# A change to a kernel

A Trainium2 kernel in raw Bass. Each change is traced through the code before it is run; then its result is given, and at the end why.

## The inputs

From the reference program:

~~~python
kernel_name = 'mk_macaron_d1_jaxref_r8_beb9ea'
_drawn_inputs = setup_inputs
def setup_inputs(seed: int=0):
    np.random.seed(seed)
    _w = jnp.asarray
    def _L0_attn_setup():
        import jax, jax.numpy as jnp
        import numpy as np
        D_MODEL = 128
        N_HEAD = 16
        HEAD_DIM = D_MODEL // N_HEAD
        EPS = 1e-06
        B, T = (4, 128)
        def _eml(x, agg, eps=EPS):
            return jnp.log(jnp.abs(x) + eps) - jnp.log(agg + eps)
        def _split_heads(t):
            b, s, _ = t.shape
            return t.reshape(b, s, N_HEAD, HEAD_DIM).transpose(0, 2, 1, 3)
        key = jax.random.key(seed)
        k0, k1, k2, k3 = jax.random.split(key, 4)
        x = jax.random.normal(k0, (B, T, D_MODEL), dtype=jnp.float32)
        bound = 0.1 / np.sqrt(D_MODEL)
        w_qkv = jax.random.uniform(k1, (3 * D_MODEL, D_MODEL), jnp.float32, -bound, bound)
        w_ky = jax.random.uniform(k2, (D_MODEL, D_MODEL), jnp.float32, -bound, bound)
        w_proj = jax.random.uniform(k3, (D_MODEL, D_MODEL), jnp.float32, -bound, bound)
        return {'x': x, 'w_qkv': w_qkv, 'w_ky': w_ky, 'w_proj': w_proj}
    _L0_attn_in = _L0_attn_setup()
    def _L0_ffn_setup():
        import jax, jax.numpy as jnp
        import numpy as np
        S, N, D, F, E = (256, 8, 128, 512, 8)
        STD = 0.02
        key = jax.random.key(seed)
        ks = jax.random.split(key, 5)
        x = jax.random.normal(ks[0], (S, N, D), dtype=jnp.float32)
        Wg = jax.random.normal(ks[1], (E, D), dtype=jnp.float32) * STD
        W1 = jax.random.normal(ks[2], (E, F, D), dtype=jnp.float32) * STD
        b1 = jnp.zeros((E, F), dtype=jnp.float32)
        W2 = jax.random.normal(ks[3], (E, D, F), dtype=jnp.float32) * STD
        b2 = jnp.zeros((E, D), dtype=jnp.float32)
        return {'x': x, 'Wg': Wg, 'W1': W1, 'b1': b1, 'W2': W2, 'b2': b2}
    _L0_ffn_in = _L0_ffn_setup()
    _d = {'L0_attn_x': _L0_attn_in['x'], 'L0_attn_w_qkv': _L0_attn_in['w_qkv'], 'L0_attn_w_ky': _L0_attn_in['w_ky'], 'L0_attn_w_proj': _L0_attn_in['w_proj'], 'L0_ffn_Wg': _L0_ffn_in['Wg'], 'L0_ffn_W1': _L0_ffn_in['W1'], 'L0_ffn_b1': _L0_ffn_in['b1'], 'L0_ffn_W2': _L0_ffn_in['W2'], 'L0_ffn_b2': _L0_ffn_in['b2']}
    _x0 = _d['L0_attn_x']
    _d['L0_attn_x'] = jax.random.normal(jax.random.fold_in(jax.random.key(seed), 1), (4, 512, 128), dtype=_x0.dtype)
    del _x0
    return _d
def setup_inputs(seed=0):
    import zlib
    import numpy as np
    out = dict(_drawn_inputs(seed))
    spreads = {'L0_ffn_b1': (0.0, 0.8), 'L0_ffn_b2': (0.0, 0.457)}
    factors = {'L0_attn_w_qkv': 8.0,
     'L0_attn_w_ky': 8.0,
     'L0_attn_w_proj': 8.0,
     'L0_ffn_Wg': 2.965,
     'L0_ffn_W1': 5.925,
     'L0_ffn_W2': 5.367}
    for name, (base, spread) in spreads.items():
        noise = np.random.default_rng([zlib.crc32(name.encode()), seed]).standard_normal(out[name].shape)
        drawn = base * np.exp(spread * noise) if base else spread * noise
        out[name] = jnp.asarray(drawn.astype(out[name].dtype))
    for name, factor in factors.items():
        out[name] = (out[name] * factor).astype(out[name].dtype)
    return out
~~~

## The kernel

This version passes the check below. Parts that the changes do not touch are left out, as marked.

~~~python
import numpy as np
import concourse.bass as bass
from concourse import mybir
from contextlib import ExitStack
P = 128
NT = 16
NB, TB = 4, 4
SEQ = TB * P
E, F = 8, 512
# ... lines 10 to 15 stand in the diff
TERMS = 3
Q_TERMS = (0, 0, 1, 1, 0, 2)
K_TERMS = (0, 1, 0, 1, 2, 0)
KROWS = HD * len(Q_TERMS)
# ... lines 20 to 25 left out
STEPS = NB * HP
LAG = HP + 4
# ... lines 28 to 32 left out
QUAD = 32
PJ_BANK = (0, 4)
QV_BANK = (2, 6)
WEIGH_TILES = (0, 1, 3, 2)
AO_K, AO_COL = 4, 256
# ... lines 38 to 40 left out
GROUPS = -(-NS // 4)
# ... lines 42 to 46 left out
N_AT = LAG + HP + 1
T_AT = N_AT + 1
P_AT = T_AT + 1
X_AT = P_AT + 1
TAIL = STEPS - LAG
# ... lines 52 to 58 stand in the diff
    e = v - 3 if v < TAIL + 3 else v - 4
    return e if e % 2 == 0 and 0 <= e < STEPS and (e < TAIL) == (v < TAIL + 3) else None
def left(v):
    return sum(leaving(u) is not None for u in range(v))
def build(nc, x_in, wattn_in, wg_in, w1_in, w2_in, b2_in, out):
    f32, bf16, u32, i32 = mybir.dt.float32, mybir.dt.bfloat16, mybir.dt.uint32, mybir.dt.int32
    ALU, ACT, AX = mybir.AluOpType, mybir.ActivationFunctionType, mybir.AxisListType.X
    ds = bass.ds
    ctx = ExitStack()
    with ctx:
        def sb(name, shape, dt=f32):
            return ctx.enter_context(nc.sbuf_tensor(name, shape, dt))
        def sem(name):
            return ctx.enter_context(nc.semaphore(name))
        X = sb("X", [P, NT, P])
# ... lines 74 to 81 left out
        AOT = R1[:, 5888:6400]
        AO = R1[:, 6400:6976].rearrange("p (i h c) -> p i h c", i=TB, h=H)
        NUM = R1[:, 6976:7488].rearrange("p (i h c) -> p i h c", i=TB, h=H)
        OT = R1[:, 7488:8000]
        QREM = OT
        stats = R1[:, 8000:8096].rearrange("p (n s) -> p n s", n=NT)
# ... lines 88 to 95 stand in the diff
        stacks = R3[:, :].bitcast(bf16).rearrange("p (s q n) -> p s q n", s=3, q=HP)
# ... lines 97 to 102 stand in the diff
        BL = R3[0:E, 12544:12672]
        BR = R3[0:E, 12672:12800]
        BT = R3[0:E, 13824:14016].bitcast(bf16).rearrange("p (t n) -> p t n", t=TERMS)
        XT = R3[:, 14784:15808].rearrange("p (r n) -> p r n", r=2)
        T3 = R3[:, 16384:24576]
        sh = T3[:, 0:128].rearrange("p (n e) -> p n e", n=NT)
        ex = T3[:, 128:256].rearrange("p (n e) -> p n e", n=NT)
        cand = T3[:, 256:384].rearrange("p (n e) -> p n e", n=NT)
        posm = T3[:, 384:512].rearrange("p (n e) -> p n e", n=NT)
        ntc = T3[:, 512:640].rearrange("p (e j) -> p e j", e=E)
        bsm = T3[:, 640:704].rearrange("p (e j) -> p e j", e=E)
        mapm = T3[:, 704:704 + NS * E].rearrange("p (s e) -> p s e", s=NS)
        rt = sb("rt", [P, 6, TB * H])
        mx, cmin, ssum, posf = (T3[:, 896 + 16 * k:912 + 16 * k] for k in range(4))
# ... lines 117 to 122 stand in the diff
        QPS = sb("QPS", [P, 2, HP, SEQ], bf16)
        QB = QPS[:, :, :, :].rearrange("p r q n -> p (r q n)")[:, 0:2 * TERMS * 2 * SEQ]\
            .rearrange("p (r t n) -> p r t n", r=2, t=TERMS)
        SP3 = (R2B[:, 0], R2B[:, 1], R2B[:, 2], QB[:, 0], QB[:, 1], R2B[:, 0])
        CL3 = sb("CL3", [P, 2, SEQ])
# ... lines 128 to 130 left out
        WG = sb("WG", [P, E])
        ident = sb("ident", [P, P])
        tri = sb("tri", [P, P])
        ones = sb("ones", [P, P])
        MA = sb("MA", [P, SEQ])
        MB = sb("MB", [P, 5 * P], i32)
# ... lines 137 to 142 stand in the diff
        seen = sb("seen", [P, TB])
        agg = sb("agg", [P, TB, 2, STEPS])
        ck = sb("ck", [P, 2, TB, H])
        coef = sb("coef", [P, NT])
# ... lines 147 to 153 stand in the diff
        s_wg = sem("gate_weights_loaded")
        s_wa = sem("attn_weights_loaded")
        s_w1 = [sem(f"w1_ring_{k}_loaded") for k in range(RING)]
        s_w2 = sem("w2_loaded")
        s_b = sem("biases_loaded")
        s_bt = sem("bias_terms_ready")
# ... lines 160 to 166 stand in the diff
        s_var = sem("variance_ready")
        s_std = sem("std_ready")
        s_xn = sem("xn_ready")
        s_tp = sem("xnt_transposed")
        s_xnt = sem("xnt_copied")
        s_sc = sem("scores_ready")
        s_sh = sem("shifted_scores")
        s_ex = sem("exp_scores")
        s_oh = sem("onehot_ready")
        s_rk = sem("ranks_ready")
        s_pos = sem("positions_ready")
        s_sct = sem("rows_scattered")
        s_xs = [[sem(f"slots_{r}_{g}_loaded") for g in range(GROUPS)] for r in range(2)]
# ... lines 180 to 186 left out
        s_yg = [sem(f"y_{b}_gathered") for b in range(NB)]
# ... lines 188 to 197 left out
        s_pa = sem("ly_ready")
# ... lines 199 to 208 left out
        s_abs = sem("abs_done")
        s_ln = sem("ln_done")
        s_av = sem("av_done")
        s_aot = sem("av_out_of_psum")
        s_aotp = sem("av_transposed")
        s_ao = sem("av_copied")
# ... lines 215 to 249 left out
        def spread(a, axis, n):
            shape = list(a.shape)
            shape[axis] = n
            return a.broadcast_to(shape)
        def ckf(b):
            return ck[:, b % 2, :, :].rearrange("p i h -> p (i h)")
# ... lines 256 to 261 stand in the diff
                sp.dma_start(X[:, b * TB:(b + 1) * TB, :],
                             x_in[b * SEQ:(b + 1) * SEQ, :].rearrange("(n p) d -> p n d", p=P))\
# ... lines 264 to 271 stand in the diff
            sp.dma_start(bs_d.rearrange("t (e n) -> e t n", e=E), BT).then_inc(s_bd, 16)
            sp.wait_ge(s_bd, 16)
            sp.dma_start(BS, bs_d).then_inc(s_bs, 16)
            def load_w1(r, s, k, first):
                e = sp.value_load(emap[0:1, s:s + 1] if first else emap[0:1, ds(s, 1)],
                                  min_val=0, max_val=E - 1)
                if not first:
                    sp.wait_ge(s_h, s + (r * NS - RING + 1))
                sp.dma_start(W1[:, k, :], w1_in[ds(e, 1), :, :].rearrange("o p n -> p (o n)"))\
                    .then_inc(s_w1[k], 16)
            def store_y(r, s):
# ... lines 283 to 297 stand in the diff
                        store_y(r, g * RING + k)
                done = (NS // RING - 1) * RING
                for k in range(NS % RING):
                    load_w1(r, done + RING + k, k, False)
                for s in range(done, NS):
                    store_y(r, s)
            slots(0)
            for u, (which, w) in enumerate(UNITS):
                if u == 2:
                    sp.wait_ge(s_xr, NT)
                dst = (QS, YS, KS)[which]
                for term, ready in enumerate((s_hi, s_mid, s_lo)):
                    sp.wait_ge(ready, 2 * (u + 1))
# ... lines 311 to 315 left out
            sp.wait_ge(s_stk[3], STACK_DMAS)
            sp.wait_ge(s_stk[4], STACK_DMAS)
            for b in range(NB):
                if b >= 2:
                    sp.wait_ge(s_pb, 6 * HP * (b - 1))
                for term, ready in enumerate((s_qhi, s_qmid, s_qlo)):
                    sp.wait_ge(ready, b + 1)
# ... lines 323 to 326 left out
            sp.wait_ge(s_pb, 6 * STEPS)
            sp.dma_start(BS, bs_d).then_inc(s_bs, 16)
            sp.wait_ge(s_pr, NB)
            sp.dma_start(W2, w2_in).then_inc(s_w2, 16)
            slots(1)
            for b in range(NB):
                sp.wait_ge(s_xr, NT + NB + TB * (b + 1))
                sp.dma_start(out[b * SEQ:(b + 1) * SEQ, :].rearrange("(n p) d -> p n d", p=P),
                             X[:, b * TB:(b + 1) * TB, :]).then_inc(s_out, 16)
# ... lines 336 to 342 stand in the diff
            pool.memset(utri[:, :], 1.0).then_inc(s_c0, 1)
            pool.memset(onesb[:, :], 1.0).then_inc(s_c0, 1)
            pool.memset(MA[:, :], CLIP).then_inc(s_c0, 1)
            pool.memset(MB[:, :], -1).then_inc(s_c0, 1)
# ... lines 347 to 358 stand in the diff
                               base=0, pattern=[[1, P]], channel_multiplier=-1).then_inc(s_c, 1)
            pool.affine_select(out=utri[:, :], in_=utri[:, :], compare_op=ALU.is_gt, fill=0.0,
                               base=0, pattern=[[1, P]], channel_multiplier=-1).then_inc(s_c, 1)
            pool.affine_select(out=MA[:, SEQ - P:SEQ], in_=MA[:, SEQ - P:SEQ], compare_op=ALU.is_ge,
                               fill=MASKED, base=0, pattern=[[-1, P]], channel_multiplier=1)\
                .then_inc(s_c, 1)
            for at in (0, P):
                pool.affine_select(out=MB[:, at:at + P], in_=MB[:, at:at + P], compare_op=ALU.is_ge,
                                   fill=0, base=0, pattern=[[1, P]], channel_multiplier=-1)\
# ... lines 368 to 379 stand in the diff
                    pool.indirect_dma_start(YG[:, n, :], None, ys_d,
                                            bass.IndirectOffsetOnAxis(posi[:, n:n + 1], 0))\
# ... lines 382 to 392 left out
            def link(ins):
                done[0] += 1
                ins.then_inc(s_pool, 1)
                pool.wait_ge(s_pool, done[0])
            def agg_sums(b):
                pool.wait_ge(s_e, 2 * TB * HP * (b + 1))
# ... lines 399 to 401 left out
                pool.tensor_scalar(by_pair[1], a, 3 * EPS, None, ALU.add).then_inc(s_apre, 1)
# ... lines 403 to 421 left out
            def key_counts(b):
# ... lines 423 to 429 left out
                pool.tensor_scalar(den, den, EPS, None, ALU.add).then_inc(s_dpre, 1)
            def scaled_q_terms(b):
# ... lines 432 to 436 left out
                pool.tensor_tensor(QP3[:, 2, :], QREM, QP3[:, 1, :], ALU.subtract).then_inc(s_qlo, 1)
            def normalise(b):
# ... lines 439 to 441 left out
                pool.wait_ge(s_ao, HP * (b + 1))
                link(pool.tensor_tensor(numf, numf, aof[:, :, 0:HD], ALU.add))
                pool.wait_ge(s_drec, b + 1)
                pool.tensor_tensor(numf, numf, spread(rt[:, 5, :].rearrange("p (n o) -> p n o", o=1),
                                                      2, HD), ALU.mult).then_inc(s_num, 1)
            for s in range(END_STEP):
                for b in range(NB):
# ... lines 449 to 455 left out
                        query_part(b)
                    if at == V_AT:
# ... lines 458 to 463 stand in the diff
        def _(act):
            def tables(number):
                act.add_instruction(mybir.InstLoadActFuncSet(
                    name=nc.get_next_instruction_name(), act_func_set_id=number,
                    engine=mybir.EngineType.Activation, ins=[], outs=[]))
            def deviations(part):
                _, b0, b1 = LN_PARTS[part]
                act.wait_ge(s_var, part + 1)
                act.activation(lnt[:, 1, b0 * TB:b1 * TB], lnt[:, 0, b0 * TB:b1 * TB], ACT.Sqrt)\
                    .then_inc(s_std, 1)
            def copy_xnt(k, b0, b1, xnt):
                for g in range(b0, b1):
                    act.wait_ge(s_tp, NB * k + g + 1)
                    act.activation(xnt[:, g * SEQ:(g + 1) * SEQ], PS[:, g % 2, :], ACT.Copy)\
                        .then_inc(s_xnt, 1)
            def gelu(r, s, k):
                act.wait_ge(s_up, s + (r * NS + 1))
                for c in range(FC):
                    if c == 0 and (not isinstance(s, int) or s >= 2):
                        act.wait_ge(s_dn, s + (r * NS - 1))
                    last = act.activation(HT[:, k % 2, c * P:(c + 1) * P],
                                          PS[:, k % 2, c * P:(c + 1) * P], ACT.Gelu,
# ... lines 486 to 492 stand in the diff
                with act.Fori(1, NS // RING) as g:
                    for k in range(RING):
                        gelu(r, g * RING + k, k)
                for s in range(NS // RING * RING, NS):
# ... lines 497 to 532 left out
            def after(s):
# ... lines 534 to 539 left out
                for b in range(NB):
                    if s == b * HP + T_AT + late(b):
                        act.wait_ge(s_ot, b + 1)
                        act.wait_ge(s_qlo, min(b + 2, NB))
                        act.activation(OT, PS[:, 7, :], ACT.Copy).then_inc(s_otc, 1)
# ... lines 545 to 553 left out
            def second_pass(v):
                act.wait_ge(s_abs, 6 * v + 6)
                wb = weights(v)
                for w in ([wb] if wb is not None else [head_weights(v, par) for par in range(2)]):
                    last = act.activation(w, w, ACT.Ln, bias=1.0, scale=1.0)
                last.then_inc(s_ln, 1)
            def av_out(v):
                act.wait_ge(s_av, TB * (v // 2 + 1))
                if v:
                    act.wait_ge(s_aotp, v // 2)
                act.activation(AOT, PS[:, av_bank(v), :], ACT.Copy).then_inc(s_aot, 1)
            tables(EXP_AND_LN)
            for s in range(END_STEP):
# ... lines 567 to 569 left out
                if s < STEPS:
                    first_pass(s, range(TB))
                if v >= TAIL + 3 and leaving(v + 1) is not None:
                    av_out(leaving(v + 1))
                if 0 <= v < STEPS:
                    second_pass(v)
                after(s)
                if s == LN_EARLY:
                    deviations(4)
            copy_xnt(2, 0, 2, XNT1)
            deviations(5)
            copy_xnt(2, 2, 4, XNT1)
            ffn(1)
        @block.vector
        def _(dve):
            done = [0]
            def mark(ins, times=1):
# ... lines 587 to 590 left out
            def link(ins):
                mark(ins)
                settle()
# ... lines 594 to 599 left out
            def layer_norm(part, xn):
                _, b0, b1 = LN_PARTS[part]
                var, std, inv, tmp = (lnt[:, j, b0 * TB:b1 * TB] for j in range(4))
                settle()
                dve.tensor_scalar(var, mv[:, b0 * TB:b1 * TB, 1], LN_EPS, None, ALU.add)\
                    .then_inc(s_var, 1)
                dve.wait_ge(s_std, part + 1)
                link(dve.reciprocal(inv, std))
                link(dve.tensor_tensor(tmp, inv, inv, ALU.mult))
                link(dve.tensor_tensor(tmp, tmp, var, ALU.mult))
                link(dve.tensor_scalar(tmp, tmp, -0.5, 1.5, ALU.mult, ALU.add))
                link(dve.tensor_tensor(inv, inv, tmp, ALU.mult))
                for n in range(b0 * TB, b1 * TB):
                    dve.tensor_scalar(xn[:, n, :], X[:, n, :], mv[:, n, 0:1], lnt[:, 2, n:n + 1],
                                      ALU.subtract, ALU.mult).then_inc(s_xn, 1)
            def over_n(a, k=NT):
# ... lines 616 to 655 stand in the diff
                    .then_inc(s_vx, 1)
            def slot_out(r, s):
                dve.wait_ge(s_dn, s + (r * NS + 1))
                dve.tensor_copy(YO[:, ds(s, 1), :], PS[:, ds((s & 1) + 6, 1), 0:P]).then_inc(s_y, 1)
            def constants():
                dve.wait_ge(s_b, 16)
                link(dve.tensor_copy(BT[:, 0, :], BL))
                link(dve.tensor_tensor(BR, BL, BT[:, 0, :], ALU.subtract))
                link(dve.tensor_copy(BT[:, 1, :], BR))
                link(dve.tensor_tensor(BR, BR, BT[:, 1, :], ALU.subtract))
                dve.tensor_copy(BT[:, 2, :], BR).then_inc(s_bt, 1)
# ... lines 667 to 675 stand in the diff
                    for k in range(4):
                        slot_out(r, g * 4 + k)
                copy_xt(r, GROUPS - 1, (NS - 4 * (GROUPS - 1)) * P)
                for s in range(4 * (GROUPS - 2), NS):
                    slot_out(r, s)
            def residual(r, b):
                dve.wait_ge(s_yg[b], 16 * TB * (r + 1))
                for n in range(b * TB, (b + 1) * TB):
                    dve.scalar_tensor_tensor(out=X[:, n, :], in0=YG[:, n, :],
                                             scalar=coef[:, n:n + 1], in1=X[:, n, :],
                                             op0=ALU.mult, op1=ALU.add).then_inc(s_xr, 1)
# ... lines 687 to 689 left out
            for part in range(2):
                for b in (2 * part, 2 * part + 1):
# ... lines 692 to 697 stand in the diff
                dve.wait_ge(s_hi, m + 1)
                if m >= 2:
                    dve.wait_ge(s_lo, m - 1)
                dve.tensor_tensor(REM[:, c, :], PS[:, PJ_BANK[m // 6] + c, :], SP3[u][:, 0, c * SEQ:(c + 1) * SEQ],
                                  ALU.subtract).then_inc(s_rem, 1)
# ... lines 703 to 720 left out
            def clip_scores(s, i, first):
                n = (i + 1) * P
                dve.wait_ge(s_pa, 4 * s + (i + 1))
                if not first:
                    dve.wait_ge(s_e, 8 * s + (2 * i - 6))
                bank = 2 * (i % 2)
# ... lines 727 to 730 left out
            def abs_scores(v, k, alone):
# ... lines 732 to 734 left out
                last = v - 4 if v >= TAIL + 3 else v - 3
# ... lines 736 to 743 left out
                bank = b_bank(k, alone)
# ... lines 745 to 771 left out
            def after(s):
# ... lines 773 to 776 left out
                for b in range(NB):
# ... lines 778 to 785 left out
                    if at == N_AT + late(b):
                        dve.wait_ge(s_dpre, b + 1)
                        dve.wait_ge(s_ao, HP * (b + 1))
# ... lines 789 to 792 left out
                    if at == X_AT + late(b):
                        dve.wait_ge(s_pr, b + 1)
                        xb = X[:, b * TB:(b + 1) * TB, :]
                        dve.tensor_tensor(xb, PS[:, 7, :].rearrange("p (n d) -> p n d", n=TB), xb,
                                          ALU.add).then_inc(s_xr, 1)
# ... lines 798 to 800 left out
            for s in range(END_STEP):
# ... lines 802 to 804 left out
                for k in range(6):
                    if s < STEPS and k < TB:
                        clip_scores(s, k, s == 0)
                    if 0 <= v < STEPS:
                        abs_scores(v, k, s >= STEPS)
                    if k == AO_K and leaving(v) is not None:
# ... lines 811 to 819 stand in the diff
        @block.tensor
# ... lines 821 to 828 stand in the diff
                        pe.wait_ge(s_xnt, NB * k + g - 1)
                    for j in range(TB):
# ... lines 831 to 856 stand in the diff
                    last = pe.transpose(PS[:, 4 + g % 2, (s % 4) * P:(s % 4 + 1) * P], XS[:, s, :],
                                        ident[:, :])
                last.then_inc(s_px, 1)
            def up(r, s):
                if s % 4 == 0:
                    pe.wait_ge(s_vx, r * GROUPS + s // 4 + 1)
                if s >= 2:
                    pe.wait_ge(s_h, r * NS + s - 1)
                pe.wait_ge(s_w1[s % RING], 16 * (r * ring_uses(s % RING) + s // RING + 1))
                for c in range(FC):
                    last = pe.matmul(PS[:, s % 2, c * P:(c + 1) * P],
# ... lines 868 to 870 left out
                last.then_inc(s_up, 1)
            def down(r, s):
                e = pe.value_load(emap[0:1, s:s + 1], min_val=0, max_val=E - 1)
                pe.wait_ge(s_h, r * NS + s + 1)
                if s >= 2:
                    pe.wait_ge(s_y, r * NS + s - 1)
                pe.matmul(PS[:, 6 + s % 2, 0:P], onesb[0:TERMS, :], BS[:, ds(e * P, P)],
                          start=True, stop=False)
                for c in range(FC):
                    last = pe.matmul(PS[:, 6 + s % 2, 0:P], HT[:, s % 2, c * P:(c + 1) * P],
                                     W2[:, ds(e * F + c * P, P)], start=False, stop=c == FC - 1)
                last.then_inc(s_dn, 1)
# ... lines 883 to 889 stand in the diff
                for s in range(NS + 1):
                    if s < NS:
# ... lines 892 to 896 left out
                    if s >= 1:
                        down(r, s - 1)
# ... lines 899 to 905 stand in the diff
                if m >= 2:
                    pe.wait_ge(s_hi, m - 1)
                    pe.wait_ge(s_rem, m - 1)
                at = w * 2 * SEQ + (m % 2) * SEQ
                pe.matmul(PS[:, PJ_BANK[m // 6] + m % 2, :], WA[:, WCOL[which], :], XNT2[:, at:at + SEQ],
                          start=True, stop=True).then_inc(s_pj, 1)
            def q_v_rows(t):
# ... lines 913 to 915 left out
                for k in range(2):
                    n = 2 * t + k
                    last = pe.matmul(PS[:, QV_BANK[t // 4] + t % 2, k * 2 * P:(k + 1) * 2 * P],
                                     XNT2[:, n * P:(n + 1) * P], WA[:, 0:2, :], start=True, stop=True)
                last.then_inc(s_qv, 1)
            pe.wait_ge(s_wa, 16)
            layer_norm(2, XN2)
            pe.wait_ge(s_xnt, NB + 2)
# ... lines 924 to 930 left out
            pe.wait_ge(s_xnt, 2 * NB)
            def scores_a(s, i):
# ... lines 933 to 936 left out
                for par in range(2):
                    rows = slice(64 * par, 64 * par + KROWS)
                    last = pe.matmul(PS[:, 2 * (i % 2) + par, 0:n],
# ... lines 940 to 942 left out
            def scores_b(v, k, alone):
# ... lines 944 to 957 left out
                rows = slice(64 * par, 64 * par + KROWS)
                at = 0
                for j in SEG_J[g]:
                    n = SEQ - j * P
                    last = pe.matmul(PS[:, b_bank(k, alone), at:at + n],
# ... lines 963 to 1006 left out
            def after(s):
# ... lines 1008 to 1015 left out
                for b in range(NB):
                    at = s - b * HP
                    if at == Q_AT:
# ... lines 1019 to 1021 left out
                        for i in range(TB):
                            last = pe.transpose(PS[:, 7, i * P:(i + 1) * P], QT[:, b * TB + i, :],
                                                ident[:, :])
                        last.then_inc(s_qt, 1)
                    if at == T_AT + late(b):
                        pe.wait_ge(s_num, b + 1)
                        for i in range(TB):
                            last = pe.transpose(PS[:, 7, i * P:(i + 1) * P],
                                                NUM[:, i, :, :].rearrange("p h c -> p (h c)"), ident[:, :])
                        last.then_inc(s_ot, 1)
                    if at == P_AT + late(b):
                        pe.wait_ge(s_otc, b + 1)
                        for i in range(TB):
                            last = pe.matmul(PS[:, 7, i * P:(i + 1) * P], OT[:, i * P:(i + 1) * P],
                                             WA[:, 4, :], start=True, stop=True)
                        last.then_inc(s_pr, 1)
            pe.wait_ge(s_qc, 4)
            pe.wait_ge(s_vc, 8)
            for s in range(END_STEP):
# ... lines 1041 to 1044 left out
                if 0 <= v < STEPS and v % HP == 0:
                    pe.wait_ge(s_qps, STACK_DMAS * (v // HP + 1))
                for k in range(6):
# ... lines 1048 to 1059 left out
                        for piece in PIECES.get(k + 6, ()):
                            weigh(v - 3, piece)
# ... lines 1062 to 1072 stand in the diff
    import concourse.bacc as bacc
    from concourse.bass_utils import run_bass_kernel_spmd
    def c(a):
        return np.ascontiguousarray(a)
    wq, wk, wv = np.split(np.asarray(L0_attn_w_qkv), 3, axis=0)
# ... lines 1078 to 1099 left out
~~~

## The check

Each version is built for the chip and then run in the instruction-level simulator with its race detector on. The run must end, and the outputs must be finite and agree with the reference within bounds. A version can fail by a data race, a semaphore race, a deadlock, NaN or inf, wrong values, a read of memory that it has not written, or a refusal by the build. The simulator fills memory that was never written with NaN and refuses most reads of bytes that still belong to an earlier tile.

## Change 1, to the kernel above

~~~diff
--- before.py
+++ after.py
@@ -10,6 +10,8 @@
 FC = F // P
 W1_W = F + FC
 RING = 4
+E_ROWS = NT * P + P
+SP_SLOTS = 8
 NS = NT + E - 1
 H, HD = 16, 8
 HP = H // 2
@@ -52,7 +54,8 @@
 TAIL_BANKS = (0, 1, 2, 4, 0, 5)
 END_STEP = (NB - 1) * HP + X_AT + 2
 LN_PARTS = ((0, 0, 2), (0, 2, 4), (1, 0, 2), (1, 2, 4), (2, 0, 3), (2, 3, 4))
-LN_EARLY = (NB - 1) * HP + N_AT + 1
+LN_EARLY = (NB - 1) * HP + LAG - 1 + HP
+ROUTE_TILES = (((0, 8), (8, 16)), ((0, 12), (12, 16)))
 def late(b):
     return int((b + 1) * HP > TAIL)
 def leaving(v):
@@ -88,8 +91,6 @@
         mv = R1[:, 8096:8128].rearrange("p (n s) -> p n s", n=NT)
         lnt = R1[:, 8128:8192].rearrange("p (k n) -> p k n", k=4)
         R2 = sb("R2", [P, 4608])
-        XN1 = R2[:, 0:2048].rearrange("p (n d) -> p n d", n=NT)
-        XNT1 = R2[:, 2048:4096]
         R2W = R2[:, :].rearrange("p (r n) -> p r n", r=3)[:, 0:3:2, 0:HEAD_W]
         R2B = R2[:, :].bitcast(bf16).rearrange("p (r t n) -> p r t n", r=3, t=TERMS)
         R3 = sb("R3", [P, 24576])
@@ -97,6 +98,9 @@
         QS, YS, KS = stacks[:, 0], stacks[:, 1], stacks[:, 2]
         XS = R3[:, 0:NS * P].rearrange("p (s d) -> p s d", s=NS)
         YO = R3[:, 2944:2944 + NS * P].rearrange("p (s d) -> p s d", s=NS)
+        XN1 = R3[:, 5888:7936].rearrange("p (n d) -> p n d", n=NT)
+        XNT1 = R3[:, 10496:12544]
+        Z = R3[:, 15808:15936]
         YG = R3[:, 20480:22528].rearrange("p (n d) -> p n d", n=NT)
         HT = R3[:, 8960:9984].rearrange("p (r n) -> p r n", r=2)
         BS = R3[0:TERMS, 9984:10496].bitcast(bf16)
@@ -117,6 +121,12 @@
         cnt, nt, bst, brow, bend = (T3[:, 960 + 8 * k:968 + 8 * k] for k in range(5))
         mapf = T3[:, 1000:1000 + NS]
         oh = T3[:, 1024:1092].bitcast(bf16).rearrange("p (n e) -> p n e", n=NT + 1)
+        posx = T3[:, 1100:1116].bitcast(u32)
+        zrow = T3[:, 1120:1128].bitcast(u32)
+        srow = T3[:, 1130:1130 + NS].bitcast(u32)
+        shift, hole = T3[:, 1160:1168], T3[:, 1168:1176]
+        holes, rowf, used = (T3[:, 1180 + 30 * k:1180 + 30 * k + NS] for k in range(3))
+        holem = T3[:, 1270:1270 + NS * E].rearrange("p (s e) -> p s e", s=NS)
         QT = sb("QT", [P, NT, P])
         VF = sb("V", [P, NT * H * (HD + 1) + QUAD])
         V = VF[:, 0:NT * H * (HD + 1)].rearrange("p (n h c) -> p n h c", n=NT, h=H)
@@ -137,6 +147,7 @@
         utri = sb("utri", [P, P], bf16)
         onesb = sb("onesb", [P, P], bf16)
         em8 = sb("em8", [P, E])
+        erow = sb("erow", [P, E])
         j128 = sb("j128", [P, NT])
         lower8 = sb("lower8", [P, E, E])
         slot_no = sb("slot_no", [P, NS])
@@ -147,7 +158,7 @@
         posi = sb("posi", [P, NT], u32)
         emap = sb("emap", [P, NS], u32)
         PS = ctx.enter_context(nc.psum_tensor("PS", [P, 8, 512], f32))
-        xs_d = nc.dram_tensor("xs_d", (NS * P, P), f32, kind="Internal").ap()
+        xs_d = nc.dram_tensor("xs_d", (E * E_ROWS, P), f32, kind="Internal").ap()
         ys_d = nc.dram_tensor("ys_d", (NS * P, P), f32, kind="Internal").ap()
         bs_d = nc.dram_tensor("bias_terms_d", (TERMS, E * P), bf16, kind="Internal").ap()
         s_x = [sem(f"x_{b}_loaded") for b in range(NB)]
@@ -160,7 +171,9 @@
         s_bd = sem("bias_terms_stored")
         s_bs = sem("bias_rows_loaded")
         s_z = sem("zero_tile_ready")
-        s_zd = sem("scratch_zeroed")
+        s_zd = sem("padding_zeroed")
+        s_row = sem("scratch_rows_ready")
+        s_cnt = sem("expert_ends_ready")
         s_c0 = sem("const_fill")
         s_c = sem("consts_ready")
         s_dve = sem("dve_chain")
@@ -256,6 +269,15 @@
         block = ctx.enter_context(nc.Block())
         def rows_of(terms, term):
             return [t for t in range(len(terms)) if terms[t] == term]
+        def load_x(engine, r, slots):
+            for s0 in range(slots[0], slots[-1] + 1, 4):
+                group = range(s0, min(s0 + 4, slots[-1] + 1))
+                rows = [engine.value_load(srow[0:1, s:s + 1], min_val=0, max_val=E * E_ROWS - P)
+                        for s in group]
+                engine.wait_ge(s_sct, 16 * NT * (r + 1))
+                engine.wait_ge(s_zd, 16 * E * (r + 1))
+                for s, row in zip(group, rows):
+                    engine.dma_start(XS[:, s, :], xs_d[ds(row, P), :]).then_inc(s_xs[r][s // 4], 16)
         @block.sync
         def _(sp):
             for b in range(NB):
@@ -264,8 +286,6 @@
                     .then_inc(s_x[b], 16)
             sp.dma_start(WG[:, :], wg_in).then_inc(s_wg, 16)
             sp.dma_start(BL, b2_in).then_inc(s_b, 16)
-            sp.wait_ge(s_z, 1)
-            sp.dma_start(xs_d.rearrange("(s p) d -> p s d", p=P), XS).then_inc(s_zd, 16)
             sp.dma_start(W2, w2_in).then_inc(s_w2, 16)
             sp.dma_start(WA[:, :, :], wattn_in).then_inc(s_wa, 16)
             sp.wait_ge(s_bt, 1)
@@ -283,15 +303,15 @@
                 sp.wait_ge(s_y, s + (r * NS + 1))
                 sp.dma_start(ys_d[ds(s * P, P), :], YO[:, ds(s, 1), :]).then_inc(s_yd, 16)
             def slots(r):
+                sp.wait_ge(s_z, r + 1)
+                sp.wait_ge(s_cnt, r + 1)
+                for e in range(E):
+                    row = sp.value_load(zrow[0:1, e:e + 1], min_val=0, max_val=E * E_ROWS - P)
+                    sp.dma_start(xs_d[ds(row, P), :], Z).then_inc(s_zd, 16)
                 sp.wait_ge(s_pos, 2 * r + 2)
                 for k in range(RING):
                     load_w1(r, k, k, True)
-                sp.wait_ge(s_sct, 16 * NT * (r + 1))
-                for g in range(0, NS, 4):
-                    s1 = min(g + 4, NS)
-                    sp.dma_start(XS[:, g:s1, :],
-                                 xs_d[g * P:s1 * P, :].rearrange("(s p) d -> p s d", p=P))\
-                        .then_inc(s_xs[r][g // 4], 16)
+                load_x(sp, r, range(0, SP_SLOTS))
                 with sp.Fori(0, NS // RING - 1) as g:
                     for k in range(RING):
                         load_w1(r, g * RING + (RING + k), k, False)
@@ -336,7 +356,7 @@
             sp.wait_ge(s_out, 16 * NB)
         @block.gpsimd
         def _(pool):
-            pool.memset(XS, 0.0).then_inc(s_z, 1)
+            pool.memset(Z, 0.0).then_inc(s_z, 1)
             pool.memset(ident[:, :], 0.0).then_inc(s_c0, 1)
             pool.memset(tri[:, :], 1.0).then_inc(s_c0, 1)
             pool.memset(ones[:, :], 1.0).then_inc(s_c0, 1)
@@ -347,12 +367,13 @@
             pool.memset(VF[:, :], 1.0).then_inc(s_c0, 1)
             ok = dict(allow_small_or_imprecise_dtypes=True)
             pool.iota(em8[:, :], [[1, E]], base=-E, channel_multiplier=0, **ok).then_inc(s_c0, 1)
+            pool.iota(erow[:, :], [[E_ROWS, E]], base=0, channel_multiplier=0, **ok).then_inc(s_c0, 1)
             pool.iota(j128[:, :], [[P, NT]], base=0, channel_multiplier=0, **ok).then_inc(s_c0, 1)
             pool.iota(lower8[:, :, :], [[1, E], [-1, E]], base=0, channel_multiplier=0, **ok)\
                 .then_inc(s_c0, 1)
             pool.iota(slot_no[:, :], [[1, NS]], base=0, channel_multiplier=0, **ok).then_inc(s_c0, 1)
             pool.iota(seen[:, :], [[P, TB]], base=1, channel_multiplier=1, **ok).then_inc(s_c0, 1)
-            pool.wait_ge(s_c0, 13)
+            pool.wait_ge(s_c0, 14)
             pool.affine_select(out=ident[:, :], in_=ident[:, :], compare_op=ALU.not_equal, fill=1.0,
                                base=0, pattern=[[-1, P]], channel_multiplier=1).then_inc(s_c, 1)
             pool.affine_select(out=tri[:, :], in_=tri[:, :], compare_op=ALU.is_ge, fill=0.0,
@@ -368,12 +389,13 @@
                     .then_inc(s_c, 1)
             pool.tensor_scalar(lower8[:, :, :], lower8[:, :, :], 0.0, None, ALU.is_gt).then_inc(s_c, 1)
             def scatter(r):
-                pool.wait_ge(s_pos, 2 * r + 1)
-                if r == 0:
-                    pool.wait_ge(s_zd, 16)
-                for n in range(NT):
-                    pool.indirect_dma_start(xs_d, bass.IndirectOffsetOnAxis(posi[:, n:n + 1], 0),
-                                            XN1[:, n, :], None).then_inc(s_sct, 16)
+                for i, (n0, n1) in enumerate(ROUTE_TILES[r]):
+                    pool.wait_ge(s_row, 2 * r + i + 1)
+                    for n in range(n0, n1):
+                        pool.indirect_dma_start(xs_d, bass.IndirectOffsetOnAxis(posx[:, n:n + 1], 0),
+                                                XN1[:, n, :], None).then_inc(s_sct, 16)
+                pool.wait_ge(s_pos, 2 * r + 2)
+                load_x(pool, r, range(SP_SLOTS, NS))
             def gather(r):
                 pool.wait_ge(s_yd, 16 * NS * (r + 1))
                 for n in range(NT):
@@ -458,6 +480,8 @@
                         key_counts(b)
                     if at == N_AT + late(b):
                         normalise(b)
+            pool.wait_ge(s_pa, TB * STEPS)
+            pool.memset(Z, 0.0).then_inc(s_z, 1)
             scatter(1)
             gather(1)
         @block.scalar
@@ -486,7 +510,7 @@
                                           bias=W1[:, k, F + c:F + c + 1])
                 last.then_inc(s_h, 1)
             def ffn(r):
-                act.wait_ge(s_sh, r + 1)
+                act.wait_ge(s_sh, 2 * r + 2)
                 act.activation(ex, sh, ACT.Exp).then_inc(s_ex, 1)
                 for k in range(RING):
                     gelu(r, k, k)
@@ -616,40 +640,60 @@
                 return spread(a.rearrange("p (o e) -> p o e", o=1), 1, k)
             def over_e(a, k=E):
                 return spread(a.rearrange("p (n o) -> p n o", o=1), 2, k)
-            def route(r):
-                dve.wait_ge(s_sc, r + 1)
-                sc = PS[:, 2, 0:NT * E].rearrange("p (n e) -> p n e", n=NT)
-                link(dve.memset(oh[:, NT, :], 0.0))
-                link(dve.reduce_max(mx, sc, axis=AX))
-                dve.tensor_tensor(sh, sc, over_e(mx), ALU.subtract).then_inc(s_sh, 1)
-                dve.wait_ge(s_sh, r + 1)
+            def route(r, i):
+                n0, n1 = ROUTE_TILES[r][i]
+                n, part = n1 - n0, 2 * r + i + 1
+                oh_, sh_, cand_, posm_ = (a[:, n0:n1, :] for a in (oh, sh, cand, posm))
+                mx_, cmin_, posf_ = (a[:, n0:n1] for a in (mx, cmin, posf))
+                def of_part(bank):
+                    return PS[:, bank + i, n0 * E:n1 * E].rearrange("p (n e) -> p n e", n=n)
+                if i == 0:
+                    link(dve.memset(oh[:, NT, :], 0.0))
+                dve.wait_ge(s_sc, part)
+                link(dve.reduce_max(mx_, of_part(2), axis=AX))
+                dve.tensor_tensor(sh_, of_part(2), over_e(mx_), ALU.subtract).then_inc(s_sh, 1)
+                dve.wait_ge(s_sh, part)
                 dve.wait_ge(s_c, 7)
-                link(dve.scalar_tensor_tensor(out=cand, in0=sh, scalar=0.0, in1=over_n(em8[:, :]),
+                link(dve.scalar_tensor_tensor(out=cand_, in0=sh_, scalar=0.0, in1=over_n(em8[:, :], n),
                                               op0=ALU.is_ge, op1=ALU.mult))
-                link(dve.tensor_reduce(cmin, cand, axis=AX, op=ALU.min))
-                dve.tensor_tensor(oh[:, 0:NT, :], over_n(em8[:, :]), over_e(cmin), ALU.is_equal)\
+                link(dve.tensor_reduce(cmin_, cand_, axis=AX, op=ALU.min))
+                dve.tensor_tensor(oh_, over_n(em8[:, :], n), over_e(cmin_), ALU.is_equal)\
                     .then_inc(s_oh, 1)
+                dve.wait_ge(s_rk, part)
+                link(dve.tensor_tensor(posm_, of_part(4), over_n(erow[:, :], n), ALU.add))
+                link(dve.tensor_tensor(posm_, posm_, oh_, ALU.mult))
+                link(dve.reduce_sum(posf_, posm_, axis=AX))
+                dve.tensor_copy(posx[:, n0:n1], posf_).then_inc(s_row, 1)
+            def slot_map(r):
+                link(dve.tensor_copy(cnt, PS[:, 5, NT * E:NT * E + E]))
+                dve.tensor_tensor(zrow, cnt, erow[:, :], ALU.add).then_inc(s_cnt, 1)
+                link(dve.tensor_tensor(ntc, over_e(cnt, NT), over_n(j128[:, :], E), ALU.is_gt))
+                link(dve.reduce_sum(nt, ntc, axis=AX))
+                link(dve.tensor_tensor(bsm, over_n(nt, E), lower8[:, :, :], ALU.mult))
+                link(dve.reduce_sum(bst, bsm, axis=AX))
+                link(dve.tensor_tensor(bend, bst, nt, ALU.add))
+                link(dve.tensor_tensor(mapm, over_e(slot_no[:, :]), over_n(bend, NS), ALU.is_ge))
+                link(dve.reduce_sum(mapf, mapm, axis=AX))
+                link(dve.tensor_scalar(mapf, mapf, float(E - 1), None, ALU.min))
+                link(dve.tensor_scalar(hole, nt, float(-P), float(E_ROWS), ALU.mult, ALU.add))
+                link(dve.tensor_tensor(holem, mapm, over_n(hole, NS), ALU.mult))
+                link(dve.reduce_sum(holes, holem, axis=AX))
+                link(dve.scalar_tensor_tensor(out=rowf, in0=slot_no[:, :], scalar=float(P), in1=holes,
+                                              op0=ALU.mult, op1=ALU.add))
+                link(dve.tensor_scalar(used, mapm[:, :, E - 1], -1.0, 1.0, ALU.mult, ALU.add))
+                link(dve.tensor_tensor(rowf, rowf, used, ALU.mult))
+                link(dve.tensor_copy(srow, rowf))
+                dve.tensor_copy(emap[:, :], mapf).then_inc(s_pos, 1)
+                link(dve.tensor_scalar(brow, bst, float(P), None, ALU.mult))
+                link(dve.tensor_tensor(shift, brow, erow[:, :], ALU.subtract))
+                link(dve.tensor_tensor(posm, oh[:, 0:NT, :], over_n(shift), ALU.mult))
+                link(dve.reduce_sum(mx, posm, axis=AX))
+                link(dve.tensor_tensor(posf, posf, mx, ALU.add))
+                dve.tensor_copy(posi[:, :], posf).then_inc(s_pos, 1)
                 dve.wait_ge(s_ex, r + 1)
                 link(dve.reduce_sum(ssum, ex, axis=AX))
                 link(dve.reciprocal(ssum, ssum))
                 link(dve.tensor_scalar(coef[:, :], ssum, 0.5, None, ALU.mult))
-                dve.wait_ge(s_rk, r + 1)
-                link(dve.tensor_copy(cnt, PS[:, 3, NT * E:NT * E + E]))
-                link(dve.tensor_tensor(ntc, over_e(cnt, NT), over_n(j128[:, :], E), ALU.is_gt))
-                link(dve.reduce_sum(nt, ntc, axis=AX))
-                link(dve.tensor_tensor(bsm, over_n(nt, E), lower8[:, :, :], ALU.mult))
-                link(dve.reduce_sum(bst, bsm, axis=AX))
-                link(dve.tensor_scalar(brow, bst, float(P), None, ALU.mult))
-                link(dve.tensor_tensor(bend, bst, nt, ALU.add))
-                link(dve.tensor_tensor(posm, PS[:, 3, 0:NT * E].rearrange("p (n e) -> p n e", n=NT),
-                                       over_n(brow), ALU.add))
-                link(dve.tensor_tensor(posm, posm, oh[:, 0:NT, :], ALU.mult))
-                link(dve.reduce_sum(posf, posm, axis=AX))
-                dve.tensor_copy(posi[:, :], posf).then_inc(s_pos, 1)
-                link(dve.tensor_tensor(mapm, over_e(slot_no[:, :]), over_n(bend, NS), ALU.is_ge))
-                link(dve.reduce_sum(mapf, mapm, axis=AX))
-                link(dve.tensor_scalar(mapf, mapf, float(E - 1), None, ALU.min))
-                dve.tensor_copy(emap[:, :], mapf).then_inc(s_pos, 1)
             def copy_xt(r, g, w):
                 dve.wait_ge(s_px, g + (r * GROUPS + 1))
                 dve.tensor_copy(XT[:, ds(g & 1, 1), 0:w], PS[:, ds((g & 1) + 4, 1), 0:w])\
@@ -667,9 +711,10 @@
                 dve.wait_ge(s_c, 7)
                 link(dve.tensor_scalar(MB[:, :], MB[:, :], 1, None, ALU.logical_shift_right))
             def ffn(r):
+                route(r, 1)
+                slot_map(r)
                 if r == 0:
                     constants()
-                route(r)
                 copy_xt(r, 0, SEQ)
                 with dve.Fori(0, GROUPS - 2) as g:
                     copy_xt(r, g + 1, SEQ)
@@ -692,6 +737,7 @@
                     dve.wait_ge(s_x[b], 16)
                     moments(b)
                 layer_norm(part, XN1)
+            route(0, 0)
             ffn(0)
             def remainder(m):
                 u, c = m // 2, m % 2
@@ -811,9 +857,9 @@
                         heads_out(leaving(v), s >= STEPS)
                 after(s)
                 if s == LN_EARLY:
-                    dve.wait_ge(s_av, TB * STEPS // 2)
                     layer_norm(4, XN1)
             layer_norm(5, XN1)
+            route(1, 0)
             ffn(1)
             for b in range(NB):
                 residual(1, b)
@@ -821,8 +867,6 @@
         def _(pe):
             def layer_norm(part, xn):
                 k, b0, b1 = LN_PARTS[part]
-                if k != 1 and b0:
-                    gate(k // 2, b0 - 1)
                 for g in range(b0, b1):
                     pe.wait_ge(s_xn, NT * k + TB * (g + 1))
                     if g >= 2:
@@ -831,26 +875,27 @@
                         last = pe.transpose(PS[:, g % 2, j * P:(j + 1) * P], xn[:, g * TB + j, :],
                                             ident[:, :])
                     last.then_inc(s_tp, 1)
-                    if k != 1 and g > b0:
-                        gate(k // 2, g - 1)
-                if k != 1 and b1 == NB:
-                    gate(k // 2, NB - 1)
-            def gate(r, g):
-                pe.wait_ge(s_xnt, 2 * NB * r + g + 1)
-                for n in range(g * TB, (g + 1) * TB):
-                    last = pe.matmul(PS[:, 2, n * E:(n + 1) * E], XNT1[:, n * P:(n + 1) * P], WG[:, :],
-                                     start=True, stop=True)
-                if g == NB - 1:
-                    last.then_inc(s_sc, 1)
-            def route(r):
-                pe.wait_ge(s_oh, r + 1)
-                pe.matmul(PS[:, 3, 0:(NT + 1) * E], utri[:, :], oh, start=True, stop=False)
-                for n in range(NT):
-                    last = pe.matmul(PS[:, 3, (n + 1) * E:(NT + 1) * E], onesb[:, :],
-                                     spread(oh[:, n:n + 1, :], 1, NT - n), start=False, stop=n == NT - 1)
+            def gate(r, i):
+                for n in range(*ROUTE_TILES[r][i]):
+                    if n % TB == 0:
+                        pe.wait_ge(s_xnt, 2 * NB * r + n // TB + 1)
+                    last = pe.matmul(PS[:, 2 + i, n * E:(n + 1) * E], XNT1[:, n * P:(n + 1) * P],
+                                     WG[:, :], start=True, stop=True)
+                last.then_inc(s_sc, 1)
+            def ranks(r, i):
+                n0, n1 = ROUTE_TILES[r][i]
+                end = n1 + i
+                pe.wait_ge(s_oh, 2 * r + i + 1)
+                pe.matmul(PS[:, 4 + i, n0 * E:end * E], utri[:, :], oh[:, n0:end, :],
+                          start=True, stop=False)
+                for n in range(end - 1):
+                    first = max(n + 1, n0)
+                    last = pe.matmul(PS[:, 4 + i, first * E:end * E], onesb[:, :],
+                                     spread(oh[:, n:n + 1, :], 1, end - first), start=False,
+                                     stop=n == end - 2)
                 last.then_inc(s_rk, 1)
             def slot_transposes(r, g):
-                pe.wait_ge(s_xs[r][g], 16)
+                pe.wait_ge(s_xs[r][g], 16 * min(4, NS - 4 * g))
                 if g >= 2:
                     pe.wait_ge(s_vx, r * GROUPS + g - 1)
                 for s in range(4 * g, min(4 * g + 4, NS)):
@@ -883,7 +928,8 @@
             def ring_uses(k):
                 return len(range(k, NS, RING))
             def ffn(r):
-                route(r)
+                gate(r, 1)
+                ranks(r, 1)
                 pe.wait_ge(s_pos, 2 * r + 2)
                 pe.wait_ge(s_bs, 16 * (r + 1))
                 slot_transposes(r, 0)
@@ -899,7 +945,9 @@
             pe.wait_ge(s_c, 7)
             pe.wait_ge(s_wg, 16)
             layer_norm(0, XN1)
+            gate(0, 0)
             layer_norm(1, XN1)
+            ranks(0, 0)
             ffn(0)
             def project(m):
                 which, w = UNITS[m // 2]
@@ -1062,11 +1110,15 @@
                     if v % 2 == 1 and TAIL + 3 <= v <= STEPS + 1:
                         for piece in TAIL_PIECES.get(k, ()):
                             weigh(v - 3, piece)
+                if s == (NB - 1) * HP + N_AT + 1:
+                    pe.wait_ge(s_abs, 6 * STEPS)
+                    pe.wait_ge(s_ao, STEPS)
+                    pe.wait_ge(s_aot, STEPS // 2)
+                    layer_norm(4, XN1)
+                    gate(1, 0)
                 after(s)
-            pe.wait_ge(s_abs, 6 * STEPS)
-            pe.wait_ge(s_ao, STEPS)
-            layer_norm(4, XN1)
             layer_norm(5, XN1)
+            ranks(1, 0)
             ffn(1)
 def kernel(L0_attn_x, L0_attn_w_qkv, L0_attn_w_ky, L0_attn_w_proj, L0_ffn_Wg, L0_ffn_W1, L0_ffn_b1,
            L0_ffn_W2, L0_ffn_b2):
~~~

### Trace

1. Hunks in order.
- Constants: `E_ROWS = NT * P + P` = 2176, `SP_SLOTS = 8`. `LN_EARLY` goes from `N_AT + 1` to `LAG - 1 + HP` past `(NB-1)*HP`. `ROUTE_TILES` is added.
- Buffers: XN1 and XNT1 leave R2 for R3[5888:7936] and R3[10496:12544]. Z is R3[15808:15936]. New T3 names are posx, zrow, srow, shift, hole, holes, rowf, used and holem. The tensor erow is new, and `xs_d` grows to 8 x 2176 rows.
- Semaphores: `s_row` and `s_cnt` are new. `s_zd`, `s_z`, `s_sc`, `s_sh`, `s_oh` and `s_rk` are counted anew.
- SP: `load_x` is added. Padding is zeroed per expert with 8 DMAs, and SP loads slots 0 to 7.
- Pool: memset of Z, iota of erow, `s_c0` 13 to 14, scatter in two parts through posx, loads of slots 8 to 22, and a second Z memset after `s_pa`.
- ACT: only `act.wait_ge(s_sh, 2 * r + 2)` changes.
- DVE: `route(r, i)`, `slot_map(r)`, and `layer_norm(4, XN1)` without its `s_av` wait.
- PE: `gate` and `ranks` by part, banks 2 to 5, `s_xs` wait 16 x slots. `layer_norm(4, XN1)` and `gate(1, 0)` move into the step loop.

2. Step numbers. H = 16 gives HP = 8, so STEPS = 32, LAG = 12 and TAIL = 20. Then N_AT = 12+8+1 = 21, T_AT = 22, P_AT = 23, X_AT = 24 and END_STEP = 24+24+2 = 50, so the last step is 49. The new LN_EARLY is 24+11+8 = 43; the old one was 46. `late(3)` tests 32 > 20 and gives 1; `late(2)` tests 24 > 20 and also gives 1.

3. T3 names. posx 1100:1116, zrow 1120:1128, srow 1130:1153, shift 1160:1168, hole 1168:1176, holes/rowf/used 1180:1203, 1210:1233, 1240:1263, holem 1270:1454. The oh tile is 17x8 bf16 = 68 words, 1024:1092. Nothing overlaps. Z at 15808 starts where XT ends.

4. Are the new XN1 bytes still being read when DVE writes them at step 43? `stacks` covers all of R3, and QS is 0:8192. `clip_scores(31, 3)` waits `s_pa` for 4*31+4 = 128, so DVE has seen the last scores_a matmul. The body of scores_b is left out, so its operands are not claimed. DVE has in any case run `abs_scores(31)` by s = 43; its waits are left out.

5. Is X ready for blocks 0 to 2 at s = 43? Block 2 adds at s = 16+24+1 = 41. The line calling moments for round 1 is left out. ACT reaches `deviations(4)` in step 43 and waits `s_var` 5, which DVE issues in its own step 43. The two meet.

6. First-round routing, DVE and PE. PE issues `gate(0,0)` for tiles 0 to 7 and waits `s_xnt` 1 and 2. It then runs `layer_norm(1)`, with waits `NB*0 + g - 1` = 1 and 2 at g = 2 and 3, and then `ranks(0,0)`. DVE runs both layer_norm parts before `route(0,0)`, so PE's transposes have their `s_xn`. `s_oh` 1 comes from route(0,0), which needs only `s_sc` 1. No cycle arises here.

7. Ranks arithmetic. For i = 1, r = 0: n0 = 8, end = 17, and the loop n = 0..15 covers columns max(n+1, 8) to 16. Each earlier tile adds to every later column, and column 16 collects all counts. `stop=n == end - 2` falls at 15. For i = 0: end = 8, n = 0..6, stop at 6. Banks 4 and 5 are read by `of_part(4)` plus i. This closes.

8. Scatter and loads. `s_row` is 2r+i+1 per part. `load_x` waits `s_sct` 256 and `s_zd` 128 for r = 0. Increments per s_xs group are 16 per slot, and `16 * min(4, NS - 4 * g)` gives 64, or 48 for the last group of 3 (NS = 23, GROUPS = 6). The counts match. Slots 0..7 and 8..22 split on a multiple of 4, so each group has one issuing queue.

9. Padding against scatter. `zrow` is count + 2176e, so Z covers rows count to count+127 of expert e, at most 2176e + 2048 + 127, still inside that region. Scattered rows are below count. They are disjoint, and the two need no order between them.

10. PE tail. The added lines sit before `after(s)`, under `if s == (NB - 1) * HP + N_AT + 1`, which is s = 24+22 = 46. There PE waits `s_abs` 192, `s_ao` 32 and `s_aot` 16, then runs `layer_norm(4, XN1)`. DVE reaches `heads_out(30)` at leaving(34) = 30, in the same step 46. The PE lines that transpose AOT are left out, so whether the `s_ao` wait is met there is not decided.

11. Suppose those three waits pass. `LN_PARTS[4]` is (2, 0, 3), so g runs 0, 1, 2. The transposes for g = 0 and 1 go to banks 0 and 1. At g = 2 the line `pe.wait_ge(s_xnt, NB * k + g - 1)` asks for 8+2-1 = 9. Who gives the ninth? The first two XNT rounds give 4 each, which PE itself counts with `pe.wait_ge(s_xnt, 2 * NB)`. Number 9 must be `copy_xnt(2, 0, 2, XNT1)` on ACT.

12. Where does ACT issue that? It stands at the indentation of `for s in range(END_STEP)`, after the loop; inside the loop ACT has only `deviations(4)` at LN_EARLY. The hunk offsets confirm that ACT's tail is unchanged: +24 after the gelu/ffn hunk and +24 before the DVE hunk.

13. Can ACT leave its loop while PE stands at step 46? ACT's `after(s)` for b = 3 fires at `s == b * HP + T_AT + late(b)` = 24+22+1 = 47 and does `act.wait_ge(s_ot, b + 1)`, which is 4. The fourth `s_ot` comes from PE's transposes of NUM at `at == T_AT + late(b)`, also s = 47, inside PE's `after(47)`. PE is held in step 46, before `after(46)`. ACT waits for PE's step 47, while PE waits for an ACT instruction behind ACT's step 47. This is a cycle.

14. Would a different reading of g = 2 break it? `gate(1, 0)` in the same place covers tiles 0 to 11 and waits `s_xnt` 9, 10 and 11. Number 11 is the first copy of `copy_xnt(2, 2, 4, XNT1)`, behind `deviations(5)`. That waits `s_var` 6 from DVE's `layer_norm(5)`, which follows DVE's X addition for b = 3 on `s_pr` 4, again from a later PE step (48). A second cycle holds independently of the first.

15. Is there a queue that could slip past? The waits stand in each engine's own instruction stream, and ACT and PE are separate streams meeting only by semaphore, as the Trainium skill's architecture page says. ACT's `copy_xnt` follows the blocked wait in its own program, so no schedule lets it run.

16. Weighing. The routing, padding and slot loads close in what is printed. The PE move into step 46 without a matching move of ACT's copies is certain on every schedule. If the undecided `s_ao` wait of step 10 failed, it would also be a hang at the same place. The forecast is a deadlock near the end of the attention loop, before any output is stored.

Verdict before the run: it deadlocks (chance of passing: 3 in 100).

### Result

The version deadlocked.

~~~text
DeadlockException: Deadlock detected!
simulate(): machine quiescent with 52 timeline(s) still parked — deadlock:
  core 0 I-1807: parked on SemWait { wait: SyncWait { sync_type: semaphore, id: 117, ant_name: Some("scratch_rows_ready"), wait_mode: sem_ge_imm, wait_value: Some(3), wait_reg: None }, receive_overhead_ns: 8 }
  core 0 I-2811: parked on SemWait { wait: SyncWait { sync_type: semaphore, id: 198, ant_name: Some("attn_out_transposed"), wait_mode: sem_ge_imm, wait_value: Some(4), wait_reg: None }, receive_overhead_ns: 4 }
  core 0 I-4384: parked on SemWait { wait: SyncWait { sync_type: semaphore, id: 200, ant_name: Some("attn_projected"), wait_mode: sem_ge_imm, wait_value: Some(4), wait_reg: None }, receive_overhead_ns: 7 }
[cut]
~~~

## Trying a fix

Steps 11 to 14 found it. In the cut message, I-2811 parked on `attn_out_transposed` at 4 is ACT's `s_ot` wait; `attn_projected` at 4 and `scratch_rows_ready` at 3 follow. ACT must supply XNT copies 9 to 11 in step 46; moving only the first two leaves step 14's cycle.

~~~diff
--- before.py
+++ after.py
@@ -601,7 +601,8 @@
                 if s == LN_EARLY:
                     deviations(4)
-            copy_xnt(2, 0, 2, XNT1)
+                if s == (NB - 1) * HP + N_AT + 1:
+                    copy_xnt(2, 0, 3, XNT1)
             deviations(5)
-            copy_xnt(2, 2, 4, XNT1)
+            copy_xnt(2, 3, 4, XNT1)
             ffn(1)
         @block.vector
~~~

ACT's three copies now follow PE's transposes inside step 46, so `s_xnt` reaches 11 before either engine needs step 47; the last copy brings 12 for `gate(1, 1)`. The `s_tp` waits also place the XNT1 writes behind PE's stack reads. What remains is risk in the left-out `after` lines of step 46, and a race or wrong value in round 1 that the hang hid. Neither is visible in the printed order, so passing is likelier than not. Chance of passing: 84 in 100.

The patched version passed the check.

The passing run confirms that step 46 can complete once ACT supplies `s_xnt` 9 to 11 there, and that the check finds no second fault; the patched version was not run on a chip. The patch cures the fault and keeps PE's early `gate(1, 0)`. Moving PE's block back behind its loop would also break the cycle, but gives up that part of the change. That `attn_out_transposed` is `s_ot` was a guess, since the line naming it is left out. The printed part of the message does not show PE's own wait, so that end of the cycle rests on the code and on the patch that passed. The try's "must" for step 46 is too strong: the three copies need only come after ACT's last `av_out`, in step 45, and before its `s_ot` wait in step 47.

## Why change 1 failed

A wait can be met only if the instruction that supplies its count can run without first needing something behind that wait. The rule comes from the code and from the Trainium skill's architecture page: each engine runs its own stream and meets others through semaphores. Before the change PE called `layer_norm(4, XN1)` after its own loop, so ACT's later copies were safe. A chip would hang too (not run).

The trace in hindsight. The forecast was right, by the true cause; step 13 decided it. Step 12's "inside the loop ACT has only `deviations(4)`" is false as written: the loop also runs `first_pass`, `av_out`, `second_pass` and `after(s)`, though no `copy_xnt`, so the conclusion stands. Step 14's second cycle is real, and the patched version removes it too. Step 10 left the `s_ao` wait open because lines were left out. The patched version keeps that wait, adds nothing that raises `s_ao`, and passes, so the wait can be met. Step 4's "The body of scores_b is left out" is too broad: part of it is printed, but not the matmul's inputs. The hang did not settle that step; the patched version's run reported no race there. Step 6's "needs only `s_sc` 1" is false as written: `route` also waits `s_c` 7 before its `s_oh`. PE waits for the same `s_c` 7 before its first transposes, so no cycle follows.

To carry over. When work on one engine moves into an earlier loop step, find for each semaphore value it waits on the increment that supplies it, and check that the supplying engine reaches that increment without first needing, directly or through other engines, anything that stands behind that wait.
